# A change to a kernel

A Trainium2 kernel in Tile for eight cores. Each change is traced through the code before it is run; then its result is given, and at the end why.

## The inputs

From the reference program:

~~~python
kernel_name = 'mk_xattn_ffn_d2_seqx_r4_192779'
~~~

The reference program's inputs, by name, type and shape, before any split over the cores:

~~~text
x: bfloat16 [4, 512, 512]
ctx_512: bfloat16 [4, 512, 128]
L0_xattn_W0: bfloat16 [8, 128, 64]
L0_xattn_a_self0: bfloat16 [8, 64]
L0_xattn_a_neigh0: bfloat16 [8, 64]
L0_xattn_b0: bfloat16 [8, 64]
L0_xattn_W1: bfloat16 [8, 512, 64]
L0_xattn_a_self1: bfloat16 [8, 64]
L0_xattn_a_neigh1: bfloat16 [8, 64]
L0_xattn_b1: bfloat16 [8, 64]
L0_ffn_gate_w: bfloat16 [8, 512]
L0_ffn_gate_proj: bfloat16 [8, 352, 512]
L0_ffn_up_proj: bfloat16 [8, 352, 512]
L0_ffn_down_proj: bfloat16 [8, 512, 352]
L1_xattn_W_k: bfloat16 [128, 128]
L1_xattn_b_k: bfloat16 [128]
L1_xattn_ln_gamma: bfloat16 [512]
L1_xattn_ln_beta: bfloat16 [512]
L1_ffn_w_gate: bfloat16 [512, 2048]
L1_ffn_w_up: bfloat16 [512, 2048]
L1_ffn_w_down: bfloat16 [2048, 512]
~~~

## The kernel

This version passes the check below.

~~~python
from concourse import mybir
import concourse.bass as bass
from concourse.masks import make_identity
BF = mybir.dt.bfloat16
F32 = mybir.dt.float32
U32 = mybir.dt.uint32
AF = mybir.ActivationFunctionType
OP = mybir.AluOpType
AX = mybir.AxisListType
ET = mybir.EngineType
def input_shard_spec():
    b = ("core_a", "core_b")
    return {"x": (b, None, None), "ctx_512": (b, None, None)}
def kernel(tc, ins, outs):
    nc = tc.nc
    with tc.sbuf_pool(name="w", bufs=1) as wp, tc.sbuf_pool(name="s", bufs=2) as sp, tc.psum_pool(name="ps", bufs=2) as ps:
        Kernel(tc, nc, ins, outs, wp, sp, ps).run()
class Ticket:
    def __init__(self, tag):
        self.tag = tag
class Sched:
    SAME, HOP = 130, 80
    def __init__(self, t0, rings):
        self.free = {e: t0 for e in "PADG"}
        self.t0 = t0
        self.rings = {k: {"free": [t0] * n, "next": 0, "wait": []} for k, n in rings.items()}
        self.ev, self.waiting, self.reqs, self.todo, self.blocked = {}, {}, [], [], 0
        self.cur = None
    class Proc:
        pass
    def spawn(self, prio, gen, t=None):
        p = Sched.Proc()
        p.prio, p.gen, p.ready, p.eng = prio, gen, (self.t0 if t is None else t), None
        p.finish = p.ready
        self.todo.append(p)
    def fire(self, name):
        self.ev[name] = self.cur.finish
        for p in self.waiting.pop(name, []):
            p.ready = max(p.ready, self.cur.finish + self.SAME)
            self.blocked -= 1
            self.todo.append(p)
    def release(self, tk):
        r = self.rings[tk.tag]
        r["free"][tk.slot] = self.cur.finish
        self.pump(r)
    def pump(self, r):
        while r["wait"] and r["free"][r["next"]] is not None:
            r["wait"].sort(key=lambda w: w[0].prio)
            p, tk = r["wait"].pop(0)
            self.grant(p, tk, r)
            self.blocked -= 1
            self.todo.append(p)
    def grant(self, p, tk, r):
        tk.slot = r["next"]
        p.ready = max(p.ready, r["free"][tk.slot] + self.SAME)
        r["free"][tk.slot] = None
        r["next"] = (tk.slot + 1) % len(r["free"])
    def advance(self, p):
        self.cur = p
        for item in p.gen:
            if isinstance(item, Ticket):
                r = self.rings[item.tag]
                if r["wait"] or r["free"][r["next"]] is None:
                    r["wait"].append((p, item))
                    self.blocked += 1
                    return
                self.grant(p, item, r)
            elif isinstance(item, (int, float)):
                p.ready = max(p.ready, item)
            elif len(item) == 1:
                if item[0] not in self.ev:
                    self.waiting.setdefault(item[0], []).append(p)
                    self.blocked += 1
                    return
                p.ready = max(p.ready, self.ev[item[0]] + self.SAME)
            else:
                e, ns = item
                p.req = item
                if p.eng is not None and p.eng != e:
                    p.ready += self.HOP
                p.eng = e
                self.reqs.append(p)
                return
    def run(self):
        while self.todo or self.reqs:
            while self.todo:
                self.advance(self.todo.pop(0))
            best = None
            for e in "PADG":
                rs = [p for p in self.reqs if p.req[0] == e]
                if not rs:
                    continue
                t = max(self.free[e], min(p.ready for p in rs))
                if best is None or t < best[0]:
                    best = (t, e, min((p for p in rs if p.ready <= t), key=lambda p: (p.prio, p.ready)))
            if best is None:
                break
            t, e, p = best
            assert t < 400000, ("stuck", list(self.waiting), {k: len(r["wait"]) for k, r in self.rings.items()})
            self.reqs.remove(p)
            p.finish = self.free[e] = t + p.req[1]
            p.ready = p.finish + self.SAME
            self.advance(p)
        assert not self.blocked, (self.waiting.keys(), {k: len(r["wait"]) for k, r in self.rings.items()})
        return max(self.free.values())
class Kernel:
    def __init__(self, tc, nc, ins, outs, wp, sp, ps):
        self.tc, self.nc, self.ins, self.outs, self.wp, self.sp, self.ps = tc, nc, ins, outs, wp, sp, ps
        self.warming = True
        self.acc, self.accn = {}, {}
    RINGS = {"g": 2, "u": 2, "acc": 2, "misc": 2, "th": 2, "sl": 2, "xf": 2, "t16": 3, "hv": 2, "hh": 3,
             "fv": 3, "fa": 2, "fC": 2, "fU": 2, "fP": 2, "fS": 2, "fh": 2}
    def bank(self, tag, dt=F32, cols=512):
        return self.ps.tile([128, cols], dt, tag=tag, name=tag)
    def buf(self, tag, shape=(128, 512), dt=BF):
        return self.sp.tile(list(shape), dt, tag=tag, bufs=self.RINGS[tag], name=tag)
    def small(self, name, n=1, dt=F32):
        return self.sp.tile([128, n], dt, tag=name, name=name)
    def run(self):
        self.loads()
        with self.tc.manual_schedule(engines={ET.PE, ET.Activation, ET.DVE}):
            S = self.S = Sched(8700, self.RINGS)
            self.gat()
            for t in range(2):
                S.spawn(20 + t, self.layer2(t))
            t = S.run()
            S = self.S = Sched(t, self.RINGS)
            for t in range(2):
                S.spawn(20 + t, self.router(t))
                S.spawn(10 + t, self.xattn(t))
                for e in range(8):
                    S.spawn(100 + t * 8 + e, self.moe(e, t))
                for g in range(4):
                    S.spawn(200 + t * 4 + g, self.ffn(g, t))
                S.spawn(1, self.finish(t))
            S.spawn(500, self.consts())
            S.run()
    def loads(self):
        nc, ins, wp = self.nc, self.ins, self.wp
        x = ins["x"][0]
        ctx = ins["ctx_512"][0]
        self.zero = wp.tile([128, 512], BF, name="zero")
        nc.vector.memset(self.zero[:], 0.0)
        first = wp.tile([128, 1], F32, name="first")
        nc.scalar.activation(first[:], self.zero[:, 0:1], AF.Exp)
        self.ident = wp.tile([128, 128], BF, name="ident")
        make_identity(nc, self.ident[:])
        self.ones = wp.tile([1, 512], BF, name="ones")
        nc.gpsimd.memset(self.ones[:], 1.0)
        self.mhalf = wp.tile([128, 1], F32, name="mhalf")
        nc.gpsimd.memset(self.mhalf[:], -0.5)
        self.tail = wp.tile([128, 1], F32, name="tail")
        nc.gpsimd.memset(self.tail[:], 1.0)
        nc.gpsimd.memset(self.tail[0:32, :], 0.0)
        self.iota8 = wp.tile([128, 8], F32, name="iota8")
        for k in range(8):
            nc.gpsimd.memset(self.iota8[:, k:k + 1], float(k))
        self.xa = wp.tile([128, 4, 512], BF, name="xa")
        nc.sync.dma_start(out=self.xa[:, 0, :], in_=x[0:128, :])
        nc.sync.dma_start(out=self.xa[:, 1:4, :], in_=x[128:512, :].rearrange("(t p) c -> p t c", p=128))
        self.cn = wp.tile([128, 4, 128], BF, name="cn")
        nc.sync.dma_start(out=self.cn[:], in_=ctx.rearrange("(t p) c -> p t c", p=128))
        self.w0 = wp.tile([128, 8, 64], BF, name="w0")
        nc.sync.dma_start(out=self.w0[:], in_=ins["L0_xattn_W0"][:, :, :].rearrange("h f o -> f h o"))
        self.brow = wp.tile([1, 2, 512], BF, name="brow")
        nc.gpsimd.dma_start(out=self.brow[:, 0, :], in_=ins["L0_xattn_b0"][:, :].rearrange("(u h) o -> u (h o)", u=1))
        nc.gpsimd.dma_start(out=self.brow[:, 1, :], in_=ins["L0_xattn_b1"][:, :].rearrange("(u h) o -> u (h o)", u=1))
        self.w1 = wp.tile([128, 8, 4, 64], BF, name="w1")
        nc.sync.dma_start(out=self.w1[:], in_=ins["L0_xattn_W1"][:, :, :].rearrange("h (p j) o -> p h j o", j=4))
        pid = nc.partition_id()
        self.own = (pid % 2) * 2
        self.xm1 = [wp.tile([128, 512], F32, name=f"xm1_{t}", tag=f"x2_{t}") for t in range(2)]
        for t in range(2):
            nc.gpsimd.tensor_scalar(out=self.xm1[t][:], in0=self.xa[:, bass.ds(self.own + t, 1), :], scalar1=-1.0, scalar2=None, op0=OP.add)
        self.wk = wp.tile([128, 128], BF, name="wk")
        nc.gpsimd.dma_start(out=self.wk[:], in_=ins["L1_xattn_W_k"][:, :])
        self.gw = wp.tile([8, 512], BF, name="gw")
        nc.gpsimd.dma_start(out=self.gw[:], in_=ins["L0_ffn_gate_w"][:, :])
        self.bk = wp.tile([1, 128], BF, name="bk")
        nc.gpsimd.dma_start(out=self.bk[:], in_=ins["L1_xattn_b_k"][:].rearrange("(u c) -> u c", u=1))
        self.gam = wp.tile([128, 512], BF, name="gam")
        self.bet = wp.tile([128, 512], BF, name="bet")
        nc.gpsimd.dma_start(out=self.gam[:], in_=ins["L1_xattn_ln_gamma"][:].rearrange("(u c) -> u c", u=1).to_broadcast([128, 512]))
        nc.gpsimd.dma_start(out=self.bet[:], in_=ins["L1_xattn_ln_beta"][:].rearrange("(u c) -> u c", u=1).to_broadcast([128, 512]))
        self.wgT, self.wuT, self.wdT = [], [], []
        gp = ins["L0_ffn_gate_proj"].rearrange("e f d -> (e f) d")
        up = ins["L0_ffn_up_proj"].rearrange("e f d -> (e f) d")
        dp = ins["L0_ffn_down_proj"].rearrange("e d f -> (e d) f")
        for q in range(4):
            g = wp.tile([128, 4, 704], BF, name=f"gT{q}")
            u = wp.tile([128, 4, 704], BF, name=f"uT{q}")
            d = wp.tile([128, 3, 1024], BF, name=f"dT{q}")
            nc.sync.dma_start_transpose(out=g[:], in_=gp[q * 704:q * 704 + 704, :])
            nc.sync.dma_start_transpose(out=u[:], in_=up[q * 704:q * 704 + 704, :])
            nc.sync.dma_start_transpose(out=d[:, 0:2, :], in_=dp[q * 1024:q * 1024 + 1024, 0:256])
            nc.sync.dma_start_transpose(out=d[:, 2:3, :], in_=dp[q * 1024:q * 1024 + 1024, 224:352])
            for i in range(2):
                self.wgT.append(g[:, :, i * 352:i * 352 + 352])
                self.wuT.append(u[:, :, i * 352:i * 352 + 352])
                self.wdT.append(d[:, :, i * 512:i * 512 + 512])
        self.wg, self.wu, self.wd = [], [], []
        for g in range(4):
            a = wp.tile([128, 4, 512], BF, name=f"wg{g}")
            b = wp.tile([128, 4, 512], BF, name=f"wu{g}")
            d = wp.tile([128, 4, 512], BF, name=f"wd{g}")
            c = slice(g * 512, g * 512 + 512)
            nc.sync.dma_start(out=a[:], in_=ins["L1_ffn_w_gate"][:, c].rearrange("(k p) f -> p k f", p=128))
            nc.sync.dma_start(out=b[:], in_=ins["L1_ffn_w_up"][:, c].rearrange("(k p) f -> p k f", p=128))
            nc.sync.dma_start(out=d[:], in_=ins["L1_ffn_w_down"][c, :].rearrange("(p j) f -> p j f", j=4))
            self.wg.append(a); self.wu.append(b); self.wd.append(d)
    def warm(self):
        nc = self.nc
        b = self.bank("acc")
        for i in range(9):
            yield "P", 427
            nc.tensor.matmul(b[:], lhsT=self.zero[:, 0:128], rhs=self.zero[:], start=True, stop=True)
        while self.warming:
            yield "P", 107
            if self.warming:
                nc.tensor.matmul(b[:, 0:256], lhsT=self.zero[:, 0:128], rhs=self.zero[:, 0:256], start=True, stop=True)
    def gat(self):
        wp, S = self.wp, self.S
        self.xm8 = wp.tile([128, 4, 8], F32, name="xm8")
        self.aT = wp.tile([128, 4, 4, 128], BF, name="aT")
        self.cT = wp.tile([128, 4, 128], BF, name="cT", tag="y0")
        self.gT = wp.tile([128, 4, 256], BF, name="gT")
        self.x1 = [wp.tile([128, 512], F32, name=f"x1_{t}") for t in range(2)]
        self.mT = [wp.tile([128, 4, 128], BF, name=f"mT{t}") for t in range(2)]
        h2 = [wp.tile([128, 2, 512], BF, name=f"h{r}", tag=f"twt{r}") for r in range(2)]
        self.h = [h2[r // 2][:, r % 2, :] for r in range(4)]
        for r in range(4):
            S.spawn(10 + r, self.layer1(r))
        S.spawn(15, self.agg())
        S.spawn(16, self.gateT())
        S.spawn(9999, self.warm())
    def layer1(self, r):
        nc, S = self.nc, self.S
        xr = self.xa[:, r, :]
        yield 11000 if r == 0 else 12200
        yield "D", 602
        nc.vector.max(out=self.xm8[:, r, :], in_=xr)
        k16 = Ticket("t16"); yield k16
        p, cnt = self.buf("t16"), self.small("ga_c")
        yield "D", 396
        nc.vector.tensor_scalar(out=p[:], in0=xr, scalar1=self.xm8[:, r, 0:1], scalar2=None, op0=OP.is_equal, op1=OP.add, accum_out=cnt[:])
        yield "D", 75
        ri = self.small("ga_ri")
        nc.vector.reciprocal(ri[:], cnt[:])
        yield "D", 163
        dg = self.small("ga_dg", 128, BF)
        nc.vector.tensor_scalar(out=dg[:], in0=self.ident[:], scalar1=ri[:], scalar2=None, op0=OP.mult)
        kg = Ticket("g"); yield kg
        tb = self.bank("g")
        yield "P", 214
        for m in range(4):
            nc.tensor.matmul(tb[:, m * 128:m * 128 + 128], lhsT=p[:, m * 128:m * 128 + 128], rhs=dg[:], start=True, stop=True)
        S.release(k16)
        yield "A", 478
        nc.scalar.copy(self.aT[:, r].rearrange("p a b -> p (a b)"), tb[:])
        S.release(kg)
        km = Ticket("misc"); yield km
        b = self.bank("misc")
        yield 13400
        yield "P", 214
        for m in range(4):
            nc.tensor.matmul(b[:, 0:128], lhsT=self.cn[:, m, :], rhs=self.aT[:, r, m, :], start=m == 0, stop=m == 3)
        yield "A", 158
        nc.scalar.copy(self.cT[:, r, :], b[:, 0:128])
        S.release(km)
        ku = Ticket("u"); yield ku
        z = self.bank("u")
        yield 14200
        yield "P", 430
        nc.tensor.matmul(z[:], lhsT=self.ones[:, 0:128], rhs=self.brow[:, 0, :], start=True, stop=False)
        nc.tensor.matmul(z[:], lhsT=self.cT[:, r, :], rhs=self.w0[:].rearrange("p h o -> p (h o)"), start=False, stop=True)
        kt = Ticket("th"); yield kt
        e = self.buf("th", dt=F32)
        yield "A", 478
        nc.scalar.activation(e[:], z[:], AF.Exp)
        yield "D", 335
        nc.vector.tensor_scalar(out=e[:], in0=e[:], scalar1=1.0, scalar2=-1.0, op0=OP.min, op1=OP.add)
        yield "D", 602
        nc.vector.tensor_tensor(out=self.h[r], in0=e[:], in1=z[:], op=OP.max)
        S.release(ku)
        S.release(kt)
        S.fire(("h", r))
    def agg(self):
        nc, S = self.nc, self.S
        gb, kg = [], []
        for m in range(4):
            yield (("h", m),)
            if m == 0:
                for i in range(2):
                    kg.append(Ticket("g")); yield kg[i]
                    gb.append(self.bank("g"))
            yield "P", 440
            hv = self.h[m].rearrange("p (f j) -> p j f", j=4)
            for j in range(4):
                nc.tensor.matmul(gb[j // 2][:, j % 2 * 256:j % 2 * 256 + 256], lhsT=hv[:, j, :], rhs=self.aT[:, bass.ds(self.own, 2), m, :], start=m == 0 and j % 2 == 0, stop=m == 3 and j % 2 == 1)
        S.fire(("gb",))
        def evac(i):
            yield (("gb",),)
            yield "DA"[i], 478 + i
            (nc.scalar.copy if i else nc.vector.tensor_copy)(self.gT[:, 2 * i:2 * i + 2, :].rearrange("p a b -> p (a b)"), gb[i][:])
            S.release(kg[i])
            S.fire(("gT", i))
        for i in range(2):
            S.spawn(12, evac(i))
    def gateT(self):
        nc, S, wp = self.nc, self.S, self.wp
        self.gwT = wp.tile([128, 4, 8], BF, name="gwT")
        yield 19000
        km = Ticket("misc"); yield km
        b = self.bank("misc", BF, 512)
        yield "P", 100
        for k in range(4):
            nc.tensor.transpose(b[:, k * 8:k * 8 + 8], self.gw[:, k * 128:k * 128 + 128], self.ident[0:8, 0:8])
        yield "A", 78
        nc.scalar.copy(self.gwT[:].rearrange("p a b -> p (a b)"), b[:, 0:32])
        S.release(km)
    def layer2(self, t):
        nc, S = self.nc, self.S
        yield (("h", 3),)
        ku = Ticket("u"); yield ku
        b = self.bank("u")
        yield "P", 214
        nc.tensor.matmul(b[:], lhsT=self.ones[:, 0:128], rhs=self.brow[:, 1, :], start=True, stop=False)
        for i in range(2):
            yield (("gT", i),)
            yield "P", 430
            for j in (2 * i, 2 * i + 1):
                nc.tensor.matmul(b[:], lhsT=self.gT[:, j, t * 128:t * 128 + 128], rhs=self.w1[:, :, j, :], start=False, stop=j == 3)
        kt = Ticket("th"); yield kt
        e = self.buf("th", dt=F32)
        yield "A", 478
        nc.scalar.activation(e[:], b[:], AF.Exp)
        ks = Ticket("sl"); yield ks
        w = self.buf("sl", dt=F32)
        yield "D", 602
        nc.vector.scalar_tensor_tensor(out=w[:], in0=b[:], scalar=0.0, in1=self.xm1[t][:], op0=OP.max, op1=OP.add)
        S.release(ku)
        yield "D", 602
        nc.vector.scalar_tensor_tensor(out=self.x1[t][:], in0=e[:], scalar=1.0, in1=w[:], op0=OP.min, op1=OP.add)
        S.release(kt)
        S.release(ks)
        yield from self.ln_T(self.x1[t][:], self.mT[t])
        S.fire(("mT", t))
        if t == 1:
            self.warming = False
    def stats(self, src, eps, res):
        nc = self.nc
        st, mv, r, r2 = self.small("st", 6), self.small("mv", 2), self.small("rv"), self.small("rstd")
        yield "D", 602
        nc.vector.bn_stats(out=st[:], in_=src)
        yield "D", 75
        nc.vector.bn_aggr(out=mv[:], in_=st[:])
        res += [mv, r2]
        yield "G", 175
        nc.gpsimd.tensor_scalar(out=r[:], in0=mv[:, 1:2], scalar1=eps, scalar2=None, op0=OP.add)
        yield "G", 505
        nc.gpsimd.tensor_tensor(out=r2[:], in0=r[:], in1=self.mhalf[:], op=OP.pow)
    def ln_T(self, src, xT):
        nc, S = self.nc, self.S
        res = []
        yield from self.stats(src, 1e-5, res)
        mv, rs = res
        k16 = Ticket("t16"); yield k16
        y = self.buf("t16")
        yield "D", 456
        nc.vector.tensor_scalar(out=y[:], in0=src, scalar1=mv[:, 0:1], scalar2=rs[:], op0=OP.subtract, op1=OP.mult)
        km = Ticket("misc"); yield km
        b = self.bank("misc", BF, 512)
        yield "P", 264
        for k in range(4):
            nc.tensor.transpose(b[:, k * 128:k * 128 + 128], y[:, k * 128:k * 128 + 128], self.ident[:])
        S.release(k16)
        yield "A", 478
        nc.scalar.copy(xT[:].rearrange("p a b -> p (a b)"), b[:])
        S.release(km)
    def router(self, t):
        nc, S, wp = self.nc, self.S, self.wp
        km = Ticket("misc"); yield km
        b = self.bank("misc")
        yield "P", 60
        for k in range(4):
            nc.tensor.matmul(b[:, 0:8], lhsT=self.mT[t][:, k, :], rhs=self.gwT[:, k, :], start=k == 0, stop=k == 3)
        mx, ix = self.small("lgm", 8), self.small("lgi", 8, U32)
        yield "D", 150
        nc.vector.max(out=mx[:], in_=b[:, 0:8])
        yield "D", 77
        nc.vector.max_index(out=ix[:], in_max=mx[:], in_values=b[:, 0:8])
        S.release(km)
        nm = self.small("nm")
        yield "D", 69
        nc.vector.tensor_scalar(out=nm[:], in0=mx[:, 0:1], scalar1=-1.0, scalar2=None, op0=OP.mult)
        ex, es = self.small("ex", 2), self.small("es")
        yield "A", 281
        nc.scalar.activation(ex[:], mx[:, 0:2], AF.Exp, bias=nm[:], accum_out=es[:])
        ixf = self.small("lgf", 2)
        yield "D", 70
        nc.vector.tensor_copy(ixf[:], ix[:, 0:2])
        er = self.small("er")
        yield "D", 75
        nc.vector.reciprocal(er[:], es[:])
        yield "D", 130
        nc.vector.tensor_scalar(out=ex[:], in0=ex[:], scalar1=er[:], scalar2=0.5, op0=OP.mult, op1=OP.mult)
        w0, w1, tw = self.small("tw0", 8), self.small("tw1", 8), self.small("tw", 8, BF)
        yield "D", 194
        nc.vector.tensor_scalar(out=w1[:], in0=self.iota8[:], scalar1=ixf[:, 1:2], scalar2=ex[:, 1:2], op0=OP.is_equal, op1=OP.mult)
        yield "D", 194
        nc.vector.tensor_scalar(out=w0[:], in0=self.iota8[:], scalar1=ixf[:, 0:1], scalar2=ex[:, 0:1], op0=OP.is_equal, op1=OP.mult)
        yield "D", 77
        nc.vector.tensor_tensor(out=tw[:], in0=w0[:], in1=w1[:], op=OP.add)
        twb = wp.tile([128, 8, 128], BF, name=f"twb{t}")
        twt = wp.tile([128, 8, 128], BF, name=f"twt{t}", tag=f"twt{t}")
        self.tw[t] = (twb, twt)
        for q in range(2):
            km = Ticket("misc"); yield km
            b = self.bank("misc")
            yield "P", 264
            for k in range(4):
                nc.tensor.matmul(b[:, k * 128:k * 128 + 128], lhsT=tw[:, q * 4 + k:q * 4 + k + 1].to_broadcast([128, 128]), rhs=self.ident[:], start=True, stop=True)
            s = slice(q * 4, q * 4 + 4)
            yield "A", 478
            nc.scalar.copy(twb[:, s, :].rearrange("p a b -> p (a b)"), b[:])
            S.release(km)
            yield "D", 230
            nc.vector.tensor_scalar(out=twt[:, s, :], in0=twb[:, s, :], scalar1=self.tail[:], scalar2=None, op0=OP.mult)
            S.fire(("tw", t, q))
    tw, x2, x3, pT, fT = {}, {}, {}, {}, {}
    FT = ((0, 128), (128, 256), (224, 352))
    PAIR = (22400, 30900, 39700, 48400)
    def accum(self, t, i, last, lhsT, rhs):
        self.nc.tensor.matmul(self.acc[t][:], lhsT=lhsT, rhs=rhs, start=self.accn[t] == 0, stop=self.accn[t] == last)
        self.accn[t] += 1
    def moe(self, e, t):
        nc, S = self.nc, self.S
        yield self.PAIR[e // 2]
        kg, ku = Ticket("g"), Ticket("u")
        yield kg
        gb = self.bank("g")
        yield ku
        ub = self.bank("u")
        xT = self.mT[t]
        for bnk, w in ((gb, self.wgT[e]), (ub, self.wuT[e])):
            for i, (f0, f1) in enumerate(self.FT):
                yield "P", 264
                for k in range(4):
                    nc.tensor.matmul(bnk[:, i * 128:i * 128 + 128], lhsT=w[:, k, f0:f1], rhs=xT[:, k, :], start=k == 0, stop=k == 3)
        kt = Ticket("th"); yield kt
        th = self.buf("th", dt=F32)[:, 0:384]
        yield "A", 371
        nc.scalar.activation(th, gb[:, 0:384], AF.Tanh, scale=0.5)
        ks = Ticket("sl"); yield ks
        s = self.buf("sl", dt=F32)[:, 0:384]
        yield "D", 469
        nc.vector.scalar_tensor_tensor(out=s, in0=th, scalar=1.0, in1=gb[:, 0:384], op0=OP.add, op1=OP.mult)
        S.release(kt)
        S.release(kg)
        kv = Ticket("hv"); yield kv
        v = self.buf("hv", (128, 3, 128))
        yield "D", 469
        nc.vector.tensor_tensor(out=v[:].rearrange("p a b -> p (a b)"), in0=s, in1=ub[:, 0:384], op=OP.mult)
        S.release(ks)
        S.release(ku)
        yield (("tw", t, e // 4),)
        kh = Ticket("hh"); yield kh
        h = self.buf("hh", (128, 3, 128))
        yield "D", 337
        nc.vector.tensor_tensor(out=h[:, 0:2, :], in0=v[:, 0:2, :], in1=self.tw[t][0][:, e:e + 1, :].to_broadcast([128, 2, 128]), op=OP.mult)
        nc.vector.tensor_tensor(out=h[:, 2, :], in0=v[:, 2, :], in1=self.tw[t][1][:, e, :], op=OP.mult)
        S.release(kv)
        if e == 0:
            self.kacc = getattr(self, "kacc", {})
            self.kacc[t] = Ticket("acc"); yield self.kacc[t]
            self.acc[t] = self.bank("acc")
            self.accn[t] = 0
            S.fire(("acc", t))
        yield (("acc", t),)
        for i in range(3):
            yield "P", 263
            self.accum(t, i, 23, h[:, i, :], self.wdT[e][:, i, :])
        S.release(kh)
        if self.accn[t] == 24:
            S.fire(("moe", t))
    def consts(self):
        nc, S, wp = self.nc, self.S, self.wp
        km = Ticket("misc"); yield km
        b = self.bank("misc", BF, 640)
        yield "P", 330
        for k in range(4):
            nc.tensor.transpose(b[:, k * 128:k * 128 + 128], self.cn[:, k, :], self.ident[:])
        nc.tensor.transpose(b[:, 512:640], self.wk[:], self.ident[:])
        cwT = wp.tile([128, 640], BF, name="cwT", tag="y1")
        yield "A", 584
        nc.scalar.copy(cwT[:], b[:])
        S.release(km)
        self.kv = wp.tile([128, 4, 128], BF, name="kv")
        km = Ticket("misc"); yield km
        b = self.bank("misc")
        yield "P", 528
        for k in range(4):
            nc.tensor.matmul(b[:, k * 128:k * 128 + 128], lhsT=cwT[:, k * 128:k * 128 + 128], rhs=cwT[:, 512:640], start=True, stop=False)
            nc.tensor.matmul(b[:, k * 128:k * 128 + 128], lhsT=self.ones[:, 0:128], rhs=self.bk[:], start=False, stop=True)
        yield "A", 478
        nc.scalar.copy(self.kv[:].rearrange("p a b -> p (a b)"), b[:])
        S.release(km)
        self.kvT = wp.tile([128, 512], BF, name="kvT")
        km = Ticket("misc"); yield km
        b = self.bank("misc")
        yield "P", 528
        nc.tensor.matmul(b[:], lhsT=cwT[:, 512:640], rhs=cwT[:, 0:512], start=True, stop=False)
        nc.tensor.matmul(b[:], lhsT=self.bk[:], rhs=self.ones[:], start=False, stop=True)
        yield "A", 478
        nc.scalar.copy(self.kvT[:], b[:])
        S.release(km)
        S.fire(("kv",))
    def xattn(self, t):
        nc, S, wp = self.nc, self.S, self.wp
        yield (("kv",),)
        yield (("moe", t),)
        x2 = wp.tile([128, 512], F32, name=f"x2_{t}", tag=f"x2_{t}")
        yield "D", 602
        nc.vector.tensor_tensor(out=x2[:], in0=self.x1[t][:], in1=self.acc[t][:], op=OP.add)
        S.release(self.kacc[t])
        pT = wp.tile([128, 4, 128], BF, name=f"pT{t}", tag=f"pT{t}")
        yield from self.ln_T(x2[:], pT)
        km = Ticket("misc"); yield km
        b = self.bank("misc")
        yield "P", 264
        for k in range(4):
            nc.tensor.matmul(b[:, 0:128], lhsT=self.kv[:, k, :], rhs=pT[:, k, :], start=k == 0, stop=k == 3)
        oT = self.small("oT", 128, BF)
        yield "A", 158
        nc.scalar.activation(oT[:], b[:, 0:128], AF.Copy, scale=512.0 ** -0.5)
        S.release(km)
        km = Ticket("misc"); yield km
        b = self.bank("misc")
        yield "P", 264
        nc.tensor.matmul(b[:], lhsT=oT[:], rhs=self.kvT[:], start=True, stop=True)
        res = []
        kx = Ticket("xf"); yield kx
        y = self.buf("xf", dt=F32)
        st = self.stats(b[:], 1e-6, res)
        for _ in range(3):
            yield next(st)
        S.spawn(5, self.drain(st, ("sm", t)))
        yield "D", 663
        nc.vector.scalar_tensor_tensor(out=y[:], in0=b[:], scalar=res[0][:, 0:1], in1=self.gam[:], op0=OP.subtract, op1=OP.mult)
        S.release(km)
        yield (("sm", t),)
        yield "D", 663
        nc.vector.scalar_tensor_tensor(out=y[:], in0=y[:], scalar=res[1][:], in1=self.bet[:], op0=OP.mult, op1=OP.add)
        nm, sm, ri = self.small("sm_nm"), self.small("sm_s"), self.small("sm_r")
        yield "D", 602
        nc.vector.tensor_reduce(out=nm[:], in_=y[:], axis=AX.X, op=OP.max, negate=True)
        kp = Ticket("xf"); yield kp
        p = self.buf("xf", dt=F32)
        yield "A", 706
        nc.scalar.activation(p[:], y[:], AF.Exp, bias=nm[:], accum_out=sm[:])
        S.release(kx)
        yield "D", 75
        nc.vector.reciprocal(ri[:], sm[:])
        x3 = wp.tile([128, 512], F32, name=f"x3_{t}", tag=f"x1_{t}")
        yield "D", 663
        nc.vector.scalar_tensor_tensor(out=x3[:], in0=p[:], scalar=ri[:], in1=x2[:], op0=OP.mult, op1=OP.add)
        S.release(kp)
        self.x3[t] = x3
        self.fT[t] = wp.tile([128, 4, 128], BF, name=f"fT{t}", tag=f"pT{t}")
        yield from self.ln_T(x3[:], self.fT[t])
        S.fire(("fT", t))
    def drain(self, gen, name):
        yield from gen
        self.S.fire(name)
    def ffn(self, g, t):
        nc, S = self.nc, self.S
        yield (("fT", t),)
        yield 55500 + 4800 * g
        kg, ku = Ticket("g"), Ticket("u")
        yield kg
        gb = self.bank("g")
        yield ku
        ub = self.bank("u")
        xT = self.fT[t]
        for bnk, w in ((gb, self.wg[g]), (ub, self.wu[g])):
            wv = w[:].rearrange("q k (p j) -> q k j p", j=4)
            for j in range(4):
                yield "P", 264
                for k in range(4):
                    nc.tensor.matmul(bnk[:, j * 128:j * 128 + 128], lhsT=wv[:, k, j, :], rhs=xT[:, k, :], start=k == 0, stop=k == 3)
        kt = Ticket("th"); yield kt
        s = self.buf("th", dt=F32)
        yield "A", 478
        nc.scalar.activation(s[:], gb[:], AF.Silu)
        S.release(kg)
        kv = Ticket("fv"); yield kv
        v = self.buf("fv", (128, 4, 128))
        yield "D", 602
        nc.vector.tensor_tensor(out=v[:].rearrange("p a b -> p (a b)"), in0=s[:], in1=ub[:], op=OP.mult)
        S.release(kt)
        S.release(ku)
        ka = Ticket("fa"); yield ka
        a = self.buf("fa", (128, 4, 128))
        yield "A", 520
        nc.scalar.activation(a[:].rearrange("p a b -> p (a b)"), v[:].rearrange("p a b -> p (a b)"), AF.Abs)
        kC = Ticket("fC"); yield kC
        C = self.buf("fC", (128, 2, 2, 128))
        yield "D", 335
        nc.vector.tensor_tensor(out=C[:], in0=a[:, 0:2, :].unsqueeze(2).to_broadcast([128, 2, 2, 128]), in1=a[:, 2:4, :].unsqueeze(1).to_broadcast([128, 2, 2, 128]), op=OP.is_ge)
        kU, kP = Ticket("fU"), Ticket("fP")
        yield kU
        U = self.buf("fU", (128, 4, 128))
        def wins():
            ue = nc.gpsimd if t == 0 else nc.vector
            yield "GD"[t], (1246, 404)[t]
            ue.tensor_tensor(out=U[:, 0:2, :], in0=C[:, :, 0, :], in1=C[:, :, 1, :], op=OP.add)
            ue.tensor_tensor(out=U[:, 2:4, :], in0=C[:, 0, :, :], in1=C[:, 1, :, :], op=OP.add)
            S.release(kC)
            S.fire(("U", g, t))
        S.spawn(190 + t * 4 + g, wins(), S.cur.finish + 200)
        yield kP
        P = self.buf("fP", (128, 4, 128))
        yield "D", 404
        nc.vector.tensor_tensor(out=P[:, 0:4:3, :], in0=a[:, 0:4:2, :], in1=a[:, 1:4:2, :], op=OP.is_ge)
        nc.vector.tensor_tensor(out=P[:, 1:3, :], in0=a[:, 1:4:2, :], in1=a[:, 0:4:2, :], op=OP.is_gt)
        S.release(ka)
        yield (("U", g, t),)
        kS = Ticket("fS"); yield kS
        R = self.buf("fS", (128, 4, 128))
        yield "D", 335
        nc.vector.tensor_tensor(out=R[:], in0=P[:], in1=U[:], op=OP.add)
        S.release(kU)
        S.release(kP)
        kh = Ticket("fh"); yield kh
        h = self.buf("fh", (128, 4, 128))
        yield "D", 670
        nc.vector.scalar_tensor_tensor(out=h[:, 0:2, :], in0=R[:, 0:2, :], scalar=1.5, in1=v[:, 0:2, :], op0=OP.is_ge, op1=OP.mult)
        nc.vector.scalar_tensor_tensor(out=h[:, 2:4, :], in0=R[:, 2:4, :], scalar=1.5, in1=v[:, 2:4, :], op0=OP.is_le, op1=OP.mult)
        S.release(kS)
        S.release(kv)
        if g == 0:
            self.kacc[t] = Ticket("acc"); yield self.kacc[t]
            self.acc[t] = self.bank("acc")
            self.accn[t] = 0
            S.fire(("facc", t))
        yield (("facc", t),)
        for j in range(4):
            yield "P", 263
            self.accum(t, j, 15, h[:, j, :], self.wd[g][:, j, :])
        S.release(kh)
        if self.accn[t] == 16:
            S.fire(("ffn", t))
    def finish(self, t):
        nc, tc, wp = self.nc, self.tc, self.wp
        yield (("ffn", t),)
        o = self.outs[0][:, :, :].rearrange("b (h t p) f -> t p (b h) f", h=2, t=2)
        y = wp.tile([128, 512], BF, name=f"y{t}", tag=f"y{t}")
        yield "D", 602
        nc.vector.tensor_tensor(out=y[:], in0=self.acc[t][:], in1=self.x3[t][:], op=OP.add)
        every = wp.tile([128, 8, 512], BF, name=f"every{t}", tag="gu"[t] + "T0")
        with tc.collective(replica_groups=[list(range(8))], shared_outs=[every[:]], sems=1) as cc:
            (recv,) = cc.sems
            cc.remote_dma_broadcast_einops(every[:], y[:], remote_sem=recv, repeat="R p f -> S p R f")
            cc.wait_inc(recv, 16, acquire=[every[:]])
        nc.sync.dma_start(out=o[t], in_=every[:])
~~~

## The check

Each version is built for the chip and then run in the instruction-level simulator with its race detector on. The run must end, and the outputs must be finite and agree with the reference within bounds. A version can fail by a data race, a semaphore race, a deadlock, NaN or inf, wrong values, a read of memory that it has not written, or a refusal by the build. The simulator fills memory that was never written with NaN and refuses most reads of bytes that still belong to an earlier tile. Tile gives a tile its slot at its first write; tiles of one tag take their slots in the order in which the code first writes them, while other ready work may be reordered; a deadlock over slots is found when the kernel is built.

## Change 1, to the kernel above

~~~diff
--- before.py
+++ after.py
@@ -4,6 +4,7 @@
 BF = mybir.dt.bfloat16
 F32 = mybir.dt.float32
 U32 = mybir.dt.uint32
+I32 = mybir.dt.int32
 AF = mybir.ActivationFunctionType
 OP = mybir.AluOpType
 AX = mybir.AxisListType
@@ -124,7 +125,12 @@
             for t in range(2):
                 S.spawn(20 + t, self.layer2(t))
             t = S.run()
+        flag = self.nc.values_load(self.flag[:], min_val=0, max_val=1)
+        with self.tc.If(flag != 0):
+            self.exact_gat()
+        with self.tc.manual_schedule(engines={ET.PE, ET.Activation, ET.DVE}):
             S = self.S = Sched(t, self.RINGS)
+            self.twb = self.wp.tile([128, 2, 8, 128], BF, name="twb", tag="w1")
             for t in range(2):
                 S.spawn(20 + t, self.router(t))
                 S.spawn(10 + t, self.xattn(t))
@@ -139,7 +145,7 @@
         nc, ins, wp = self.nc, self.ins, self.wp
         x = ins["x"][0]
         ctx = ins["ctx_512"][0]
-        self.zero = wp.tile([128, 512], BF, name="zero")
+        self.zero = wp.tile([128, 512], BF, name="zero", tag="kvT")
         nc.vector.memset(self.zero[:], 0.0)
         first = wp.tile([128, 1], F32, name="first")
         nc.scalar.activation(first[:], self.zero[:, 0:1], AF.Exp)
@@ -147,6 +153,12 @@
         make_identity(nc, self.ident[:])
         self.ones = wp.tile([1, 512], BF, name="ones")
         nc.gpsimd.memset(self.ones[:], 1.0)
+        self.ones2 = wp.tile([128, 128], BF, name="ones2")
+        nc.gpsimd.memset(self.ones2[:], 1.0)
+        self.hmask = wp.tile([128, 2], BF, name="hmask")
+        nc.gpsimd.memset(self.hmask[:], 0.0)
+        nc.gpsimd.memset(self.hmask[0:64, 0:1], 1.0)
+        nc.gpsimd.memset(self.hmask[64:128, 1:2], 1.0)
         self.mhalf = wp.tile([128, 1], F32, name="mhalf")
         nc.gpsimd.memset(self.mhalf[:], -0.5)
         self.tail = wp.tile([128, 1], F32, name="tail")
@@ -165,13 +177,16 @@
         self.brow = wp.tile([1, 2, 512], BF, name="brow")
         nc.gpsimd.dma_start(out=self.brow[:, 0, :], in_=ins["L0_xattn_b0"][:, :].rearrange("(u h) o -> u (h o)", u=1))
         nc.gpsimd.dma_start(out=self.brow[:, 1, :], in_=ins["L0_xattn_b1"][:, :].rearrange("(u h) o -> u (h o)", u=1))
-        self.w1 = wp.tile([128, 8, 4, 64], BF, name="w1")
+        self.w1 = wp.tile([128, 8, 4, 64], BF, name="w1", tag="w1")
         nc.sync.dma_start(out=self.w1[:], in_=ins["L0_xattn_W1"][:, :, :].rearrange("h (p j) o -> p h j o", j=4))
         pid = nc.partition_id()
         self.own = (pid % 2) * 2
         self.xm1 = [wp.tile([128, 512], F32, name=f"xm1_{t}", tag=f"x2_{t}") for t in range(2)]
         for t in range(2):
             nc.gpsimd.tensor_scalar(out=self.xm1[t][:], in0=self.xa[:, bass.ds(self.own + t, 1), :], scalar1=-1.0, scalar2=None, op0=OP.add)
+        self.av = wp.tile([8, 4, 2, 64], BF, name="av", tag="kv")
+        for i, n in enumerate(("self0", "neigh0", "self1", "neigh1")):
+            nc.gpsimd.dma_start(out=self.av[:, i, 0, :], in_=ins["L0_xattn_a_" + n][:, :])
         self.wk = wp.tile([128, 128], BF, name="wk")
         nc.gpsimd.dma_start(out=self.wk[:], in_=ins["L1_xattn_W_k"][:, :])
         self.gw = wp.tile([8, 512], BF, name="gw")
@@ -232,6 +247,15 @@
             S.spawn(10 + r, self.layer1(r))
         S.spawn(15, self.agg())
         S.spawn(16, self.gateT())
+        self.mv = wp.tile([128, 4, 2], F32, name="xmv")
+        self.hn = wp.tile([128, 4], F32, name="hn")
+        self.cnn = wp.tile([128, 4], F32, name="cnn")
+        self.flag = wp.tile([1, 1], I32, name="flag")
+        S.spawn(40, self.check_v())
+        S.spawn(30, self.check())
+        for r in range(4):
+            S.spawn(60 + r, self.check_x(r))
+            S.spawn(50 + r, self.check_h(r))
         S.spawn(9999, self.warm())
     def layer1(self, r):
         nc, S = self.nc, self.S
@@ -318,6 +342,196 @@
         yield "A", 78
         nc.scalar.copy(self.gwT[:].rearrange("p a b -> p (a b)"), b[:, 0:32])
         S.release(km)
+    LIMIT = 500.0 ** 2 / 2 / 1.1
+    def check_x(self, r):
+        nc, S = self.nc, self.S
+        yield 17000
+        st = self.small("xst", 6)
+        yield "D", 602
+        nc.vector.bn_stats(out=st[:], in_=self.xa[:, r, :])
+        yield "D", 75
+        nc.vector.bn_aggr(out=self.mv[:, r, :], in_=st[:])
+        S.fire(("cx", r))
+    def check_h(self, r):
+        nc, S = self.nc, self.S
+        yield (("h", r),)
+        junk = self.sp.tile([128, 512], BF, tag="junk", bufs=1, name="junk")
+        yield "A", 613
+        nc.scalar.activation(junk[:], self.h[r], AF.Square, accum_out=self.hn[:, r:r + 1])
+        yield "A", 200
+        nc.scalar.activation(junk[:, 0:128], self.cn[:, r, :], AF.Square, accum_out=self.cnn[:, r:r + 1])
+        S.fire(("ch", r))
+    def check_v(self):
+        nc, S, wp = self.nc, self.S, self.wp
+        yield 18500
+        km = Ticket("misc"); yield km
+        b = self.bank("misc", BF, 512)
+        nc.gpsimd.tensor_copy(self.av[:, :, 1, :], self.av[:, :, 0, :])
+        yield "P", 200
+        for i in range(4):
+            nc.tensor.transpose(b[:, i * 8:i * 8 + 8], self.av[:, i].rearrange("h a o -> h (a o)"), self.ident[0:8, 0:8])
+        ab0, ab1 = wp.tile([128, 2, 8], BF, name="ab0"), wp.tile([128, 2, 8, 2], BF, name="ab1")
+        yield "D", 200
+        nc.vector.tensor_tensor(out=ab0[:].rearrange("p i (q t) -> p (i q) t", t=2), in0=b[:, 0:16].rearrange("p (i q t) -> p (i q) t", q=4, t=2),
+                                in1=self.hmask[:].unsqueeze(1).to_broadcast([128, 8, 2]), op=OP.mult)
+        nc.vector.tensor_tensor(out=ab1[:].rearrange("p i h t -> p (i h) t"), in0=b[:, 16:32].unsqueeze(2).to_broadcast([128, 16, 2]),
+                                in1=self.hmask[:].unsqueeze(1).to_broadcast([128, 16, 2]), op=OP.mult)
+        S.release(km)
+        vb = self.bank("acc")
+        blocks = [(self.w0[:, 2 * q:2 * q + 2, :], ab0[:, :, 2 * q:2 * q + 2]) for q in range(4)]
+        blocks += [(self.w1[:, h, 2 * i:2 * i + 2, :], ab1[:, :, h, :]) for h in range(8) for i in range(2)]
+        for c in range(5):
+            km = Ticket("misc"); yield km
+            b = self.bank("misc")
+            yield "P", 428
+            for i in range(4):
+                nc.tensor.matmul(b[:, i * 128:i * 128 + 128], lhsT=blocks[4 * c + i][0].rearrange("p a o -> p (a o)"), rhs=self.ident[:], start=True, stop=True)
+            kx = Ticket("t16"); yield kx
+            wT = self.buf("t16")
+            yield "A", 478
+            nc.scalar.copy(wT[:], b[:, 0:512])
+            S.release(km)
+            yield "P", 60
+            for i in range(4):
+                k = (4 * c + i) * 4
+                nc.tensor.matmul(vb[:, k:k + 4], lhsT=wT[:, i * 128:i * 128 + 128], rhs=blocks[4 * c + i][1], start=True, stop=True)
+            S.release(kx)
+        self.V = wp.tile([128, 5, 2, 8], BF, name="V")
+        sv, svb = self.small("sv", 2), self.small("svb", 2, BF)
+        junk = self.sp.tile([128, 512], BF, tag="junk", bufs=1, name="junk")
+        yield "A", 220
+        nc.scalar.activation(junk[:, 0:16], vb[:, 0:16], AF.Square, accum_out=sv[:, 0:1])
+        nc.scalar.activation(junk[:, 16:80], vb[:, 16:80], AF.Square, accum_out=sv[:, 1:2])
+        yield "D", 300
+        for i in range(2):
+            nc.vector.tensor_copy(self.V[:, 0, i, :].rearrange("p (q t) -> p q t", t=2), vb[:, 0:16].rearrange("p (q s t) -> p s q t", s=2, t=2)[:, i])
+            nc.vector.tensor_copy(self.V[:, 1:5, i, :].rearrange("p (a t) h -> p a t h", t=2), vb[:, 16:80].rearrange("p (h a s t) -> p s a t h", a=2, s=2, t=2)[:, i])
+        nc.vector.tensor_copy(svb[:], sv[:])
+        km = Ticket("misc"); yield km
+        b = self.bank("misc")
+        yield "P", 30
+        nc.tensor.matmul(b[:, 0:2], lhsT=self.ones2[:], rhs=svb[:], start=True, stop=True)
+        self.vn = wp.tile([128, 2], F32, name="vn")
+        yield "D", 70
+        nc.vector.tensor_copy(self.vn[:], b[:, 0:2])
+        S.release(km)
+        S.fire(("cv",))
+    def check(self):
+        nc, S = self.nc, self.S
+        for r in range(4):
+            yield (("cx", r),)
+        r1, rs, u, t = self.small("cr1", 4), self.small("crs", 4), self.small("cu", 4), self.sp.tile([128, 4, 8], F32, tag="ct", name="ct")
+        xm0 = self.xm8[:, :, 0:1]
+        yield "G", 1600
+        nc.gpsimd.tensor_scalar(out=r1[:], in0=self.mv[:, :, 1], scalar1=1e-5, scalar2=None, op0=OP.add)
+        nc.gpsimd.tensor_tensor(out=rs[:], in0=r1[:], in1=self.mhalf[:].to_broadcast([128, 4]), op=OP.pow)
+        nc.gpsimd.tensor_tensor(out=u[:], in0=self.xm8[:, :, 0], in1=self.mv[:, :, 0], op=OP.subtract)
+        nc.gpsimd.tensor_tensor(out=u[:], in0=u[:], in1=rs[:], op=OP.mult)
+        nc.gpsimd.tensor_tensor(out=t[:], in0=xm0.to_broadcast([128, 4, 8]), in1=self.xm8[:], op=OP.subtract)
+        nc.gpsimd.tensor_tensor(out=t[:], in0=t[:], in1=rs[:].unsqueeze(2).to_broadcast([128, 4, 8]), op=OP.mult)
+        I = self.sp.tile([128, 4, 12], BF, tag="cI", name="cI")
+        yield "D", 300
+        nc.vector.tensor_scalar(out=I[:, :, 0:8], in0=t[:], scalar1=1e-5, scalar2=None, op0=OP.is_ge)
+        nc.vector.tensor_scalar(out=I[:, :, 8], in0=t[:, :, 7], scalar1=1e-5, scalar2=None, op0=OP.is_ge)
+        nc.vector.tensor_scalar(out=I[:, :, 9], in0=u[:], scalar1=1.8592, scalar2=None, op0=OP.is_ge)
+        nc.vector.scalar_tensor_tensor(out=I[:, :, 0:8], in0=t[:], scalar=0.0, in1=I[:, :, 0:8], op0=OP.is_le, op1=OP.max)
+        yield (("cv",),)
+        for r in range(4):
+            yield (("ch", r),)
+        yield "D", 260
+        nc.vector.tensor_scalar(out=I[:, :, 10], in0=self.cnn[:], scalar1=self.vn[:, 0:1], scalar2=self.LIMIT, op0=OP.mult, op1=OP.is_le)
+        nc.vector.tensor_scalar(out=I[:, :, 11], in0=self.hn[:], scalar1=self.vn[:, 1:2], scalar2=self.LIMIT, op0=OP.mult, op1=OP.is_le)
+        km = Ticket("misc"); yield km
+        b = self.bank("misc")
+        yield "P", 40
+        nc.tensor.matmul(b[0:1, 0:48], lhsT=self.ones2[:, 0:1], rhs=I[:].rearrange("p a b -> p (a b)"), start=True, stop=True)
+        n = self.small("cn")
+        yield "D", 90
+        nc.vector.tensor_reduce(out=n[0:1, :], in_=b[0:1, 0:48], axis=AX.X, op=OP.add)
+        S.release(km)
+        yield "D", 70
+        nc.vector.tensor_scalar(out=self.flag[:], in0=n[0:1, :], scalar1=128.0 * 48 - 0.5, scalar2=None, op0=OP.is_lt)
+    def exact_gat(self):
+        nc, tc, own = self.nc, self.tc, self.own
+        b = self.bank("misc", BF, 512)
+        cin = self.buf("fP")
+        for m in range(4):
+            nc.tensor.transpose(b[:, m * 128:m * 128 + 128], self.cn[:, m, :], self.ident[:])
+        nc.scalar.copy(cin[:], b[:])
+        self.exact_layer(0, [cin], range(4))
+        hin = [self.buf(n) for n in ("fP", "fS", "fS", "fh")]
+        for j in range(4):
+            b = self.bank("misc", BF, 512)
+            for m in range(4):
+                nc.tensor.transpose(b[:, m * 128:m * 128 + 128], self.h[m].rearrange("p (f j) -> p j f", j=4)[:, j, :], self.ident[:])
+            nc.scalar.copy(hin[j][:], b[:])
+        self.exact_layer(1, hin, [own, own + 1])
+        S = self.S = Sched(0, self.RINGS)
+        for t in range(2):
+            S.spawn(t, self.ln_T(self.x1[t][:], self.mT[t]))
+        S.run()
+    def exact_layer(self, l, xin, rows):
+        nc, tc = self.nc, self.tc
+        feat = [self.buf(n) for n in ("fv", "fa", "fC", "fU")]
+        for m in range(4):
+            b = self.bank("g")
+            for j, xi in enumerate(xin):
+                w = self.w1[:, :, j, :] if l else self.w0[:]
+                nc.tensor.matmul(b[:], lhsT=xi[:, m * 128:m * 128 + 128], rhs=w, start=j == 0, stop=j == len(xin) - 1)
+            nc.scalar.copy(feat[m][:], b[:])
+        xr, mr, z = [], [], []
+        for i, r in enumerate(rows):
+            z.append(self.buf("th" if i < 2 else "sl", dt=F32))
+            xr.append(self.sp.tile([128, 512], BF, tag="hh", bufs=3, name="xr") if l else self.xa[:, r, :])
+            if l:
+                nc.vector.tensor_copy(xr[i][:], self.xa[:, bass.ds(r, 1), :])
+                xr[i] = xr[i][:]
+            res = []
+            for _ in self.stats(xr[i], 1e-5, res):
+                pass
+            q = self.sp.tile([128, 2], F32, tag="exq", bufs=4, name="exq")
+            nc.vector.tensor_copy(q[:, 0:1], res[0][:, 0:1])
+            nc.vector.tensor_copy(q[:, 1:2], res[1][:])
+            mr.append(q)
+        with tc.For_i(0, 8) as h:
+            for i, r in enumerate(rows):
+                b = self.bank("g")
+                for j, xi in enumerate(xin):
+                    vs = self.V[:, l + j, 0, bass.ds(h, 1)].to_broadcast([128, 512])
+                    vn = self.V[:, l + j, 1, bass.ds(h, 1)].to_broadcast([128, 128])
+                    nc.tensor.matmul(b[:], lhsT=xi[:, bass.ds(r * 128, 128)], rhs=vs, start=j == 0, stop=False)
+                    nc.tensor.matmul(b[:], lhsT=vn, rhs=xi[:], start=False, stop=j == len(xin) - 1)
+                e, t = self.buf("xf", dt=F32), self.buf("xf", dt=F32)
+                nc.scalar.copy(e[:], b[:])
+                nc.vector.scalar_tensor_tensor(out=e[:], in0=e[:], scalar=0.2, in1=e[:], op0=OP.mult, op1=OP.max)
+                nc.vector.tensor_scalar(out=t[:], in0=xr[i], scalar1=mr[i][:, 0:1], scalar2=mr[i][:, 1:2], op0=OP.subtract, op1=OP.mult)
+                nc.vector.tensor_scalar(out=t[:], in0=t[:], scalar1=-1.0, scalar2=1e10, op0=OP.add, op1=OP.mult)
+                nc.vector.tensor_tensor(out=e[:], in0=e[:], in1=t[:], op=OP.add)
+                nm, sm, ri = self.small("sm_nm"), self.small("sm_s"), self.small("sm_r")
+                nc.vector.tensor_reduce(out=nm[:], in_=e[:], axis=AX.X, op=OP.max)
+                nc.vector.tensor_scalar(out=e[:], in0=e[:], scalar1=nm[:], scalar2=None, op0=OP.subtract)
+                nc.scalar.activation(t[:], e[:], AF.Exp, accum_out=sm[:])
+                nc.vector.reciprocal(ri[:], sm[:])
+                p, pT = self.buf("t16"), self.buf("t16")
+                nc.vector.tensor_scalar(out=p[:], in0=t[:], scalar1=ri[:], scalar2=None, op0=OP.mult)
+                b = self.bank("misc", BF, 512)
+                for m in range(4):
+                    nc.tensor.transpose(b[:, m * 128:m * 128 + 128], p[:, m * 128:m * 128 + 128], self.ident[:])
+                nc.scalar.copy(pT[:], b[:])
+                b = self.bank("u")
+                for m in range(4):
+                    nc.tensor.matmul(b[:, 0:64], lhsT=pT[:, m * 128:m * 128 + 128], rhs=feat[m][:, bass.ds(h * 64, 64)], start=m == 0, stop=m == 3)
+                nc.vector.tensor_copy(z[i][:, bass.ds(h * 64, 64)], b[:, 0:64])
+        b = self.bank("g")
+        nc.tensor.matmul(b[:], lhsT=self.ones[:, 0:128], rhs=self.brow[:, l, :], start=True, stop=True)
+        for i in range(len(rows)):
+            e = self.buf("xf", dt=F32)
+            nc.vector.tensor_tensor(out=z[i][:], in0=z[i][:], in1=b[:], op=OP.add)
+            nc.vector.tensor_scalar(out=e[:], in0=z[i][:], scalar1=0.0, scalar2=None, op0=OP.min)
+            nc.scalar.activation(e[:], e[:], AF.Exp)
+            nc.vector.scalar_tensor_tensor(out=e[:] if l else self.h[i], in0=e[:], scalar=-1.0, in1=z[i][:], op0=OP.add, op1=OP.max)
+            if l:
+                nc.vector.tensor_tensor(out=self.x1[i][:], in0=e[:], in1=xr[i], op=OP.add)
     def layer2(self, t):
         nc, S = self.nc, self.S
         yield (("h", 3),)
@@ -411,7 +625,7 @@
         nc.vector.tensor_scalar(out=w0[:], in0=self.iota8[:], scalar1=ixf[:, 0:1], scalar2=ex[:, 0:1], op0=OP.is_equal, op1=OP.mult)
         yield "D", 77
         nc.vector.tensor_tensor(out=tw[:], in0=w0[:], in1=w1[:], op=OP.add)
-        twb = wp.tile([128, 8, 128], BF, name=f"twb{t}")
+        twb = self.twb[:, t]
         twt = wp.tile([128, 8, 128], BF, name=f"twt{t}", tag=f"twt{t}")
         self.tw[t] = (twb, twt)
         for q in range(2):
@@ -495,7 +709,7 @@
         yield "A", 584
         nc.scalar.copy(cwT[:], b[:])
         S.release(km)
-        self.kv = wp.tile([128, 4, 128], BF, name="kv")
+        self.kv = wp.tile([128, 4, 128], BF, name="kv", tag="kv")
         km = Ticket("misc"); yield km
         b = self.bank("misc")
         yield "P", 528
@@ -505,7 +719,7 @@
         yield "A", 478
         nc.scalar.copy(self.kv[:].rearrange("p a b -> p (a b)"), b[:])
         S.release(km)
-        self.kvT = wp.tile([128, 512], BF, name="kvT")
+        self.kvT = wp.tile([128, 512], BF, name="kvT", tag="kvT")
         km = Ticket("misc"); yield km
         b = self.bank("misc")
         yield "P", 528
~~~

### Trace

1. The diff, hunk by hunk.
- `I32` is added.
- `run`: the first schedule closes, `values_load(self.flag)`, `If(flag != 0)` around `exact_gat`, then a second manual schedule; `twb` goes into tag `w1`.
- `loads`: `zero` gets tag `kvT`; new `ones2`, `hmask`; `w1` gets tag `w1`; `av` gets tag `kv`, with four DMAs.
- `gat`: `mv`, `hn`, `cnn`, `flag`; spawns of `check_v` (40), `check` (30), `check_x` (60+r), `check_h` (50+r).
- New functions: `check_x` (`xst`), `check_h` (`junk`, bufs=1), `check_v` (`misc`, `t16`, an `acc` bank, `junk`), `check`, `exact_gat`, `exact_layer`.
- `router`, `consts`: `twb`, `kv`, `kvT` use the shared tags.

2. Shared tags. `w1` is 8·4·64·2 = 4096 B and `twb` 2·8·128·2 = 4096 B. `av` is 4·2·64·2 = 1024 B, as is `kv`. `zero` and `kvT` are 1024 B each. The old owners' last reads are in the first schedule or the `If`, and the new owners are first written in the second schedule. Closed.

3. SBUF, in bytes. Large weights 118784; growth of tags `gT0` and `uT0` for `every` 5120; other large `wp` tiles about 44032; rings 35328 with `hh` now 3·1024. That gives 203264. Small tiles add about 5800, of which `junk` is 1024. The sum, near 209100, is below about 208 KiB. The two `twb` tiles gave back 4096, so the change does not grow the total.

4. `check_v` values. Transposing `av[:, i]` gives partition a·64+o, column h. `ab0` masks by half t. Block q=0 gives `vb` columns 0..3 as (s,t); block h=7,i=1 is k=76..79. `"p (q s t)"` and `"p (h a s t)"` read them back in that order. Each matmul has start=True and none accumulates, so the cleared bits do no harm. Each DVE op has at most one PSUM input, as the PSUM page of the Trainium skill requires. `vb` takes the second `acc` bank beside `warm`'s. Closed.

5. `check` and the flag. `I` has 48 columns summed over 128 rows, 6144 when all hold; the threshold is 6143.5. Columns 10 and 11 are written before the matmul. The sum is fp32 and the flag becomes 0 or 1. Closed.

6. `exact_gat`. `fP` holds `cin`, then one of `hin`; `fS` two, `fh` one; `th` and `sl` hold the four `z`; `exq` has four slots for four rows. Nothing exceeds its bufs. Closed.

7. `xst` has bufs=2 and no ticket. The order is s0, s1, a0, s2, a1: after each 602 ns op the older `bn_aggr` is ready with the lower priority number, so at most two are live. Closed.

8. `junk` has bufs=1 and no ticket: `tag="junk", bufs=1`. In `check_h` the tile is written by `activation(junk[:], self.h[r], ...)`, then, after `yield "A", 200`, by `activation(junk[:, 0:128], ...)`. Can another `check_h` write its own `junk` between the two? ACT order is fixed by `manual_schedule`. After the first write, `p.ready = p.finish + self.SAME` keeps the process out for 130 ns, and a ready process with a lower number then goes first. The times are needed.

9. A number yielded to `advance` does not suspend; only `p.ready` moves. So at the start `gateT` passes `yield 19000` and takes `misc` slot 0, and `check_v` passes `yield 18500` and takes slot 1. `layer1` rows 0..3 all queue for `misc`, with `aT` done by about 17578.

10. Releases. `check_v`: P 18500–18700, D 18956–19156, frees slot 1, but `pump` looks at slot `next` = 0, still held. `gateT`: P 19044–19144, A 19354–19432. Then row 0 gets slot 0 (ready 19432+130+80 = 19642) and row 1 gets slot 1 (19156+130+80 = 19366). Row 1 overtakes row 0: P 19366–19580 against 19687–19901.

11. From there: row 1 A 19790–19948, row 0 A 20111–20269. The `u` matmuls run at 20245–20675 (row 1) and 20675–21105 (row 0). Exp: row 1 20885–21363, row 0 21363–21841. DVE: row 1's 335 op at 21573–21908. `check`'s G work, about 20168–21768, puts its 300 ns DVE op at 21978–22278. Then row 0's 335 op 22278–22613, row 1's 602 op 22613–23215, row 0's 602 op 23215–23817. So ("h",1) fires near 23215 and ("h",0) near 23817.

12. ACT then. `check_v`'s first copy (its P 22209–22637) runs 22847–23325. `check_h(1)` is ready at 23345 and writes `junk` 23345–23958; its second write is ready only at 24088. `check_h(0)` is ready at 23947, number 50. Row 2's exp waits for `u` freed at 23215 and a 430 ns matmul, so it is ready after about 24060. At 23958 ACT takes `check_h(0)`.

13. Does this depend on the few nanoseconds of margin? If `check_h(0)` became ready anywhere before 24088 it would still go first, and if both wait behind a higher-priority exp, 50 beats 51. Row 1 firing before row 0, about 602 ns apart against a 613 ns op plus 130, makes the interleaving robust to small errors.

14. Consequence. ACT's order is junk(1) first write, junk(0) first write, junk(1) second write. junk(0) needs the only slot, which is released after all accessors of junk(1). The last of those stands later in ACT's fixed order, so ACT waits on itself. The tiles lack the `Ticket` that the rings use, so `Sched` does not see it; its own asserts do not fire.

15. Remaining ring check: `check_v` holds `misc` while asking for `t16`, and `ln_T` holds `t16` while asking for `misc`. With two `ln_T` and three `t16` slots one is likely left for `check_v`, though `pump` looks only at slot `next`. Likely closed.

16. Weighing: values, space and shared tags close. The single-slot `junk`, written twice by processes whose writes interleave on ACT, is the fault, met when the slots are assigned at build. The forecast is a slot deadlock; the uncertainty lies in the hand-traced times.

Verdict before the run: it deadlocks (chance of passing: 15 in 100).

### Result

The version deadlocked.

~~~text
concourse.bass_interp.DeadlockException: Deadlock detected!
Tile junk_431 (needed by I-443, InstActivation from kernel.py::360) is waiting for a slot of tag 'junk' (without tag= or offset=, a tile's tag is its name) of pool 's' (bufs=1); all of that tag's slots are held by junk_422.
Tile every0_2180 (needed by I-2182, InstRemoteDMABroadcastHostgenTriggerAnt from kernel.py::875) is waiting for a slot of tag 'gT0' of pool 'w' (bufs=1); all of that tag's slots are held by gT0_172.
If the tiles on a line above must be live at the same time, raise bufs= for their tag or give some of them another tag.
Core 0, ins I-451, InstActivation from kernel.py::303 deadlocked waiting for instruction I-443, InstActivation from kernel.py::360 to start in instruction I-451
Core 0, ins I-457, InstActivation from kernel.py::303 deadlocked waiting for instruction I-451, InstActivation from kernel.py::303 to start in instruction I-457
Core 0, ins I-458, InstTensorScalarPtr from kernel.py::305 deadlocked waiting for instruction I-451, InstActivation from kernel.py::303 to complete in instruction I-458
Core 0, ins I-463, InstActivation from kernel.py::362 deadlocked waiting for instruction I-443, InstActivation from kernel.py::360 to complete in instruction I-463
Core 0, ins I-463, InstActivation from kernel.py::362 deadlocked waiting for instruction I-457, InstActivation from kernel.py::303 to start in instruction I-463
Core 0, ins I-464, InstTensorTensor from kernel.py::307 deadlocked waiting for instruction I-451, InstActivation from kernel.py::303 to complete in instruction I-464
Core 0, ins I-464, InstTensorTensor from kernel.py::307 deadlocked waiting for instruction I-458, InstTensorScalarPtr from kernel.py::305 to complete in instruction I-464
Core 0, ins I-466, InstTensorCopy from kernel.py::392 deadlocked waiting for instruction I-463, InstActivation from kernel.py::362 to start in instruction I-466
[cut]
~~~

## Trying a fix

Steps 8 and 14 found this fault. `junk_431`, wanted by I-443 (line 360), waits for the only slot, held by `junk_422`; I-463 (line 362) stands behind I-443 on ACT. The `yield "A", 200` between the two writes admits the other process, so both writes need one turn.

~~~diff
--- before.py
+++ after.py
@@ -357,7 +357,6 @@
         yield (("h", r),)
         junk = self.sp.tile([128, 512], BF, tag="junk", bufs=1, name="junk")
-        yield "A", 613
+        yield "A", 813
         nc.scalar.activation(junk[:], self.h[r], AF.Square, accum_out=self.hn[:, r:r + 1])
-        yield "A", 200
         nc.scalar.activation(junk[:, 0:128], self.cn[:, r, :], AF.Square, accum_out=self.cnn[:, r:r + 1])
         S.fire(("ch", r))
~~~

Each `check_h` now emits both writes of its `junk` back to back on ACT, as `check_v` already does, so no other first write can fall between them and one slot is enough. No byte is added. The order of later work shifts a little, but the tickets count the rings. The `gT0` line should vanish as a consequence. The risk left is a second fault in the `If` arm, which the deadlock hid. Chance of passing: 70 in 100.

The patched version passed the check.

The run confirms that keeping the two writes of each `check_h` together clears the slot deadlock, and that nothing behind it fails this check; the patched version was not run on a chip. It does not show which rows owned the two tiles. The patch cures the fault and gives up only the chance for other ACT work to run between the two writes. A `Ticket` for `junk`, taken in `check_h` and `check_v`, was another place to mend.

## Why change 1 failed

Tile frees a slot only after all accesses of the tile that holds it, and `manual_schedule` keeps each listed engine in the order that `Sched` emitted. A single-slot tile therefore needs all its ACT writes before the next tile's first write. Before the change there was no `junk` tag, and the ring tiles, which are written across yields, were counted by a `Ticket`, but for the `acc` bank of `warm`.

On a chip. The build stops while the instructions are being ordered, so no program exists and nothing reaches a chip.

The trace in hindsight. The trace's forecast was right. Steps 8 and 14 decided it, and they hold. The message settles the doubt over the hand-traced times of steps 9 to 13: an interleaving did occur. It does not print which rows own the two tiles, so rows 1 and 0 remain likely. Two exps also stand behind the foreign first write, followed by the second write of that same foreign tile; step 14's three-item order did not list them. If the rows are those, step 13's rule, 50 before 51, puts the second write to the held tile after these. The space total in step 3 was partly an estimate; the patched version adds no tile and passed.

To carry over. When a hand-written scheduler fixes an engine's order, check every tile it does not ticket: no more tiles of one tag may be open at once in the emitted order than the tag has slots, where the accesses that free a slot stand behind the waiting write on its engine or depend on it. With one slot, all accesses of one tile that stand on the engine of the next tile's first write must be emitted before that write. A yield between them is safe where no other process can write a tile of that tag meanwhile, or where a `Ticket` makes it wait; otherwise another process's first write can land in between and close a cycle.
